# A change to a kernel

A Trainium2 kernel in Tile for eight cores. Each change is traced through the code before it is run; then its result is given, and at the end why.

## The reference

~~~python
import numpy as np
import jax
import jax.numpy as jnp
def _softmax(x, axis=-1):
    return jax.nn.softmax(x, axis=axis)
def _gelu(x):
    return jax.nn.gelu(x, approximate=True)
def _silu(x):
    return jax.nn.silu(x)
def _sigmoid(x):
    return jax.nn.sigmoid(x)
def _layernorm(x, axis=-1, eps=1e-05):
    m = jnp.mean(x, axis=axis, keepdims=True)
    v = jnp.var(x, axis=axis, keepdims=True)
    return (x - m) / jnp.sqrt(v + eps)
def _scatter_add(tgt, idx, src, axis=0):
    return tgt.at[idx].add(src)
def _segment_sum(src, seg, n):
    return jax.ops.segment_sum(src, seg, n)
kernel_name = 'mk_sandwich_d1_jaxref_r8_9dc564'
def setup_float32(seed: int=0):
    np.random.seed(seed)
    _w = jnp.asarray
    def _L0_attn_setup():
        import jax, jax.numpy as jnp
        import numpy as np
        D_MODEL = 128
        NHEAD = 16
        D_K = D_MODEL // NHEAD
        MAX_REL = 128
        key = jax.random.key(0)
        ks = jax.random.split(key, 6)
        B, S = (4, 256)
        s = 1.0 / np.sqrt(D_MODEL)
        x = jax.random.normal(ks[0], (B, S, D_MODEL), dtype=jnp.float32)
        W_qkv = jax.random.normal(ks[1], (D_MODEL, 3 * D_MODEL), dtype=jnp.float32) * s
        b_qkv = jnp.zeros((3 * D_MODEL,), dtype=jnp.float32)
        W_out = jax.random.normal(ks[2], (D_MODEL, D_MODEL), dtype=jnp.float32) * s
        b_out = jnp.zeros((D_MODEL,), dtype=jnp.float32)
        rel_bias = jax.random.normal(ks[3], (2 * MAX_REL + 1, NHEAD), dtype=jnp.float32) * 0.02
        return {'x': x, 'W_qkv': W_qkv, 'b_qkv': b_qkv, 'W_out': W_out, 'b_out': b_out, 'rel_bias': rel_bias}
    _L0_attn_in = _L0_attn_setup()
    def _L0_ffn_setup():
        import jax, jax.numpy as jnp
        import numpy as np
        D_IN, D_HID = (128, 512)
        def _ternary(key, shape):
            return jax.random.randint(key, shape, -1, 2).astype(jnp.float32)
        def _tlin(x, w, s):
            return jnp.einsum('bsi,oi->bso', x, w) * s
        key = jax.random.key(0)
        ks = jax.random.split(key, 12)
        inv = lambda fan: 1.0 / np.sqrt(fan).astype(np.float32)
        return {'x': jax.random.normal(ks[0], (4, 256, D_IN), dtype=jnp.float32), 'w1_w': _ternary(ks[1], (D_HID, D_IN)), 'w1_s': jax.random.uniform(ks[2], (D_HID,), dtype=jnp.float32) * inv(D_IN), 'w2_w': _ternary(ks[3], (D_HID, D_IN)), 'w2_s': jax.random.uniform(ks[4], (D_HID,), dtype=jnp.float32) * inv(D_IN), 'h1_w': _ternary(ks[5], (D_HID, D_HID)), 'h1_s': jax.random.uniform(ks[6], (D_HID,), dtype=jnp.float32) * inv(D_HID), 'h2_w': _ternary(ks[7], (D_HID, D_HID)), 'h2_s': jax.random.uniform(ks[8], (D_HID,), dtype=jnp.float32) * inv(D_HID), 'w3_w': _ternary(ks[9], (D_IN, D_HID)), 'w3_s': jax.random.uniform(ks[10], (D_IN,), dtype=jnp.float32) * inv(D_HID)}
    _L0_ffn_in = _L0_ffn_setup()
    _d = {'L0_attn_x': _L0_attn_in['x'], 'L0_attn_W_qkv': _L0_attn_in['W_qkv'], 'L0_attn_b_qkv': _L0_attn_in['b_qkv'], 'L0_attn_W_out': _L0_attn_in['W_out'], 'L0_attn_b_out': _L0_attn_in['b_out'], 'L0_attn_rel_bias': _L0_attn_in['rel_bias'], 'L0_ffn_w1_w': _L0_ffn_in['w1_w'], 'L0_ffn_w1_s': _L0_ffn_in['w1_s'], 'L0_ffn_w2_w': _L0_ffn_in['w2_w'], 'L0_ffn_w2_s': _L0_ffn_in['w2_s'], 'L0_ffn_h1_w': _L0_ffn_in['h1_w'], 'L0_ffn_h1_s': _L0_ffn_in['h1_s'], 'L0_ffn_h2_w': _L0_ffn_in['h2_w'], 'L0_ffn_h2_s': _L0_ffn_in['h2_s'], 'L0_ffn_w3_w': _L0_ffn_in['w3_w'], 'L0_ffn_w3_s': _L0_ffn_in['w3_s']}
    _x0 = _d['L0_attn_x']
    _d['L0_attn_x'] = jax.random.normal(jax.random.fold_in(jax.random.key(0), 1), (8, 256, 128), dtype=_x0.dtype)
    del _x0
    return _d
def reference_float32(L0_attn_x, L0_attn_W_qkv, L0_attn_b_qkv, L0_attn_W_out, L0_attn_b_out, L0_attn_rel_bias, L0_ffn_w1_w, L0_ffn_w1_s, L0_ffn_w2_w, L0_ffn_w2_s, L0_ffn_h1_w, L0_ffn_h1_s, L0_ffn_h2_w, L0_ffn_h2_s, L0_ffn_w3_w, L0_ffn_w3_s):
    def _L0_attn_ref(x, W_qkv, b_qkv, W_out, b_out, rel_bias):
        import jax, jax.numpy as jnp
        import numpy as np
        D_MODEL = 128
        NHEAD = 16
        D_K = D_MODEL // NHEAD
        MAX_REL = 128
        B, S, D = x.shape
        qkv = x @ W_qkv + b_qkv
        qkv = qkv.reshape(B, S, 3, NHEAD, D_K)
        q, k, v = (qkv[:, :, 0], qkv[:, :, 1], qkv[:, :, 2])
        scores = jnp.einsum('bihd,bjhd->bhij', q, k) / jnp.sqrt(jnp.float32(D_K))
        idxs = jnp.arange(S)
        rel = jnp.clip(idxs[:, None] - idxs[None, :] + MAX_REL, 0, 2 * MAX_REL)
        bias = rel_bias[rel]
        scores = scores + jnp.transpose(bias, (2, 0, 1))[None]
        attn = jax.nn.softmax(scores, axis=-1)
        out = jnp.einsum('bhij,bjhd->bihd', attn, v).reshape(B, S, D)
        return out @ W_out + b_out
    def _L0_ffn_ref(x, w1_w, w1_s, w2_w, w2_s, h1_w, h1_s, h2_w, h2_s, w3_w, w3_s):
        import jax, jax.numpy as jnp
        import numpy as np
        D_IN, D_HID = (128, 512)
        def _ternary(key, shape):
            return jax.random.randint(key, shape, -1, 2).astype(jnp.float32)
        def _tlin(x, w, s):
            return jnp.einsum('bsi,oi->bso', x, w) * s
        h = jax.nn.silu(_tlin(x, w1_w, w1_s)) * _tlin(x, w2_w, w2_s)
        h = jax.nn.gelu(_tlin(h, h1_w, h1_s), approximate=False)
        h = jax.nn.gelu(_tlin(h, h2_w, h2_s), approximate=False)
        return _tlin(h, w3_w, w3_s)
    x = L0_attn_x
    x = x + _layernorm(_L0_attn_ref(_layernorm(x, axis=-1), L0_attn_W_qkv, L0_attn_b_qkv, L0_attn_W_out, L0_attn_b_out, L0_attn_rel_bias), axis=-1)
    x = x + _layernorm(_L0_ffn_ref(_layernorm(x, axis=-1), L0_ffn_w1_w, L0_ffn_w1_s, L0_ffn_w2_w, L0_ffn_w2_s, L0_ffn_h1_w, L0_ffn_h1_s, L0_ffn_h2_w, L0_ffn_h2_s, L0_ffn_w3_w, L0_ffn_w3_s), axis=-1)
    return x
_drawn_inputs = setup_float32
def setup_float32(seed=0):
    import zlib
    import numpy as np
    out = dict(_drawn_inputs(seed))
    spreads = {'L0_attn_b_qkv': (0.0, 0.1), 'L0_attn_b_out': (0.0, 0.1)}
    factors = {'L0_attn_rel_bias': 7.081}
    for name, (base, spread) in spreads.items():
        noise = np.random.default_rng([zlib.crc32(name.encode()), seed]).standard_normal(out[name].shape)
        drawn = base * np.exp(spread * noise) if base else spread * noise
        out[name] = jnp.asarray(drawn.astype(out[name].dtype))
    for name, factor in factors.items():
        out[name] = (out[name] * factor).astype(out[name].dtype)
    return out
def setup_inputs():
    return {k: jnp.asarray(v).astype(jnp.bfloat16) for k, v in setup_float32(0).items()}
def reference(**inputs):
    out = reference_float32(**{k: v.astype(jnp.float32) for k, v in inputs.items()})
    return jax.tree.map(lambda v: v.astype(jnp.bfloat16), out)
~~~

## The kernel

This version passes the check below.

~~~python
import math
from contextlib import ExitStack
from concourse import mybir
import concourse.bass as bass
ACT = mybir.ActivationFunctionType
ALU = mybir.AluOpType
AX = mybir.AxisListType
BF = mybir.dt.bfloat16
F32 = mybir.dt.float32
def input_shard_spec():
    return {"L0_attn_x": (("core_a", "core_b", "hbm"), None, None)}
def kernel(tc, ins, outs):
    nc = tc.nc
    out = outs[0]
    x = ins["L0_attn_x"][0]
    P = 128
    EPS = 1e-5
    with ExitStack() as es:
        cp = es.enter_context(tc.sbuf_pool(name="const", bufs=1))
        wk = es.enter_context(tc.sbuf_pool(name="work", bufs=2))
        pp = es.enter_context(tc.sbuf_pool(name="probs", bufs=8))
        ps_o = es.enter_context(tc.psum_pool(name="ps_o", bufs=1))
        ps_m = es.enter_context(tc.psum_pool(name="ps_m", bufs=2))
        ps_w = es.enter_context(tc.psum_pool(name="ps_w", bufs=1))
        es_s = ExitStack()
        ps_s = es_s.enter_context(tc.psum_pool(name="ps_s", bufs=2))
        dp = es.enter_context(tc.tile_pool(name="dram", bufs=1, space=bass.MemoryType.DRAM))
        def masked(t):
            return t.rearrange("p (a w) -> p a w", w=136)[:, :, 0:P].rearrange("p a (g q) -> p a g q", q=32)[:, :, :, 0:8]
        def loads():
            nc.sync.dma_start(out=x_sb[:], in_=x.rearrange("(h p) d -> p h d", p=P))
            rb = ins["L0_attn_rel_bias"]
            nc.scalar.dma_start(out=rb4[:].rearrange("p k h -> p (k h)"), in_=bass.AP(tensor=rb[0:P, :].tensor, offset=0, ap=[[32, P], [1, 48]]))
            nc.sync.dma_start(out=wqkv[:], in_=ins["L0_attn_W_qkv"][:, :])
            nc.sync.dma_start(out=bqr[0:1, :], in_=ins["L0_attn_b_qkv"].rearrange("(o d) -> o d", o=1))
            for nm in ("w2_s", "w1_s"):
                nc.sync.dma_start(out=scl[nm][:], in_=ins["L0_ffn_" + nm].rearrange("(p c) -> p c", c=4))
            nc.sync.dma_start(out=w1n[:], in_=ins["L0_ffn_w1_w"].rearrange("(p c) i -> p c i", c=4))
            nc.sync.dma_start(out=w2n[:], in_=ins["L0_ffn_w2_w"].rearrange("(p c) i -> p c i", c=4))
            nc.sync.dma_start(out=wo[:], in_=ins["L0_attn_W_out"][:, :])
            nc.sync.dma_start(out=bo[0:1, :], in_=ins["L0_attn_b_out"].rearrange("(o d) -> o d", o=1))
        def loads2():
            with nc.allow_non_contiguous_dma(reason="scale column"):
                nc.sync.dma_start(out=s3[:], in_=ins["L0_ffn_w3_s"].rearrange("(p o) -> p o", o=1))
            for nm in ("h1_s", "h2_s"):
                nc.sync.dma_start(out=scl[nm][:], in_=ins["L0_ffn_" + nm].rearrange("(p c) -> p c", c=4))
        def ct(shape, dt, nm):
            return cp.tile(shape, dt, name=nm)
        ones = ct([P, 2 * P], BF, "ones")
        ident = ct([P, P], BF, "ident")
        e127 = ct([P, P + 1], BF, "e127")
        sel0 = ct([P, P], BF, "sel0")
        mhalf = ct([P, 2], F32, "mhalf")
        dz = ct([P, 512], BF, "dz")
        warm = ct([P, 2], F32, "warm")
        x_sb = ct([P, 2, P], BF, "x_sb")
        rbc = ct([P, 3, 16], BF, "rbc")
        rb4 = ct([P, 3, 16], BF, "rb4")
        wqkv = ct([P, 3 * P], BF, "wqkv")
        bqr = ct([P, 3 * P], BF, "bqr")
        bqm = ct([P, 544], BF, "bqm")
        w1n = ct([P, 4, P], BF, "w1n")
        w2n = ct([P, 4, P], BF, "w2n")
        h1n = ct([P, 4, 512], BF, "h1n")
        h2n = ct([P, 4, 512], BF, "h2n")
        w3n = ct([P, 512], BF, "w3n")
        wo = ct([P, P], BF, "wo")
        bo = ct([P, P], BF, "bo")
        s3 = ct([P, 1], BF, "s3")
        scl = {nm: ct([P, 4], BF, "sc_" + nm) for nm in ("w1_s", "w2_s", "h1_s", "h2_s")}
        sf = {nm: ct([P, 4], F32, "sf_" + nm) for nm in ("w1_s", "w2_s", "h1_s", "h2_s")}
        ext_sb = ct([16, 512], BF, "ext_sb")
        ext_d = dp.tile([16, 512], BF, name="ext_d")
        raw_d = dp.tile([16, 512], BF, name="raw_d")
        tb = [ct([P, 8, 258], BF, f"tb{g}") for g in range(2)]
        st = ct([P, 2, 6], F32, "st")
        mv = ct([P, 2, 2], F32, "mv")
        ve0 = ct([P, 2], F32, "ve0")
        ve0p = ct([P, 2], F32, "ve0p")
        ebias = ct([P, 1], F32, "ebias")
        wqm = ct([P, 544], BF, "wqm")
        xc = ct([P, 2, P], F32, "xc")
        hn = ct([P, 2, P], BF, "hn")
        hTj = ct([P, 2, 2, 64], BF, "hTj")
        qm = [ct([P, 4, P], BF, f"qm{h}") for h in range(2)]
        kT = ct([P, 2, P], BF, "kT")
        vext = ct([P, 2, 16, 9], BF, "vext")
        w1T = ct([P, 4, P], BF, "w1T")
        w2T = ct([P, 4, P], BF, "w2T")
        h1T = ct([P, 4, 4, P], BF, "h1T")
        h2T = ct([P, 4, 4, P], BF, "h2T")
        w3T = ct([P, 4, P], BF, "w3T")
        dgs = {nm: ct([P, 4, P], BF, "dg_" + nm) for nm in ("w1_s", "w2_s")}
        dg3 = ct([P, P], BF, "dg3")
        icent = ct([P, P], BF, "icent")
        woc = ct([P, P], BF, "woc")
        boc = ct([P, P], BF, "boc")
        mo = ct([P, 2], F32, "mo")
        mo2 = ct([P, 2], F32, "mo2")
        hTjf = hTj[:].rearrange("p j r s -> p j (r s)")
        V, S, T, G = nc.vector, nc.scalar, nc.tensor, nc.gpsimd
        cur = {"wk": wk}
        def pow_rs(ve, n, tagn):
            rs = cur["wk"].tile([P, n], F32, name="rs", tag="rs" + tagn)
            G.tensor_tensor(out=rs[:], in0=ve, in1=mhalf[:, 0:n], op=ALU.pow)
            return rs
        def diag(eng, nm, c):
            eng.tensor_scalar(out=dgs[nm][:, c, :], in0=ident[:], scalar1=sf[nm][:, c:c + 1], scalar2=None, op0=ALU.mult)
        def keep_warm(tile_, n, w=512):
            for c in range(0, n * w, P):
                T.matmul(tile_[:, c % w:c % w + P], ones[:, 0:P], dz[:, 0:P], start=True, stop=True)
        def small_w(wn, nm, pst):
            for c in range(4):
                T.matmul(pst[:, c, :], wn[:, c, :], dgs[nm][:, c, :], start=True, stop=True)
        def big_w(wn, c2, pool, tag):
            pst = pool.tile([P, 2, 4, P], BF, name="wt_ps", tag=tag)
            for c in range(2):
                for e in range(4):
                    T.transpose(pst[:, c, e, :], wn[:, 2 * c2 + c, :].rearrange("p (q e) -> p e q", e=4)[:, e, :], ident[:])
            return pst
        def big_ev(eng, pst, wT, c2):
            dst = wT[:, 2 * c2:2 * c2 + 2, :, :]
            eng.copy(out=dst, in_=pst[:]) if eng is S else eng.tensor_copy(out=dst, in_=pst[:])
        def attn_scores(half, gp, J):
            s_ps = s0_ps if (half, gp, J) == (0, 0, 0) else ps_s.tile([P, 2, 4, P], F32, name="s_ps", tag="s")
            for g2 in range(2):
                g = 2 * gp + g2
                rows = slice(32 * g, 32 * g + 32)
                T.matmul(s_ps[:, g2, :, :].rearrange("p a i -> p (a i)"), kT[rows, J, :], qm[half][rows, :, :].rearrange("p a i -> p (a i)"), start=True, stop=True)
            return s_ps
        def attn_exp(s_ps):
            pe_ = pp.tile([P, 8, P], BF, name="pexp", tag="pexp")
            S.activation(pe_[:], s_ps[:].rearrange("p g a i -> p (g a) i"), ACT.Exp, scale=1.0 / math.sqrt(8.0))
            return pe_
        def attn_mul(eng, half, gp, J, pe_, pm, k0, k1):
            u0 = P * half - 2 * J + 2
            eng.tensor_tensor(out=pm[:, k0:k1, :], in0=pe_[:, k0:k1, :], in1=tb[gp][:, k0:k1, u0:u0 + P], op=ALU.mult)
        def attn_av(half, gp, J, pm, heads=range(8)):
            for hh in heads:
                h = 8 * gp + hh
                T.matmul(o_all[:, half, h, :], pm[:, hh, :], vext[:, J, h, :], start=(half + gp + J + hh == 0), stop=True, skip_group_check=True)
        chk = ct([P, 112], BF, "chk")
        cjunk = ct([1, 112], F32, "cjunk")
        n_f = ct([1, 1], F32, "n_f")
        n_i = ct([1, 1], mybir.dt.int32, "n_i")
        def in_range(src, n, lo, hi, dst):
            ge = wk.tile([P, n], F32, name="ge", tag=f"ge{n}")
            le = wk.tile([P, n], F32, name="le", tag=f"le{n}")
            G.tensor_scalar(out=ge[:], in0=src, scalar1=lo, scalar2=None, op0=ALU.is_ge)
            G.tensor_scalar(out=le[:], in0=src, scalar1=hi, scalar2=None, op0=ALU.is_le)
            G.tensor_tensor(out=dst, in0=ge[:], in1=le[:], op=ALU.mult)
        rdens = ct([P, 32], F32, "rdens")
        def check():
            V.scalar_tensor_tensor(out=chk[:, 0:32], in0=rdens[:], scalar=1e-30, in1=rdens[:], op0=ALU.max, op1=ALU.is_equal)
            V.scalar_tensor_tensor(out=chk[:, 32:64], in0=rdens[:], scalar=1e20, in1=rdens[:], op0=ALU.min, op1=ALU.is_equal)
        def check_ext():
            in_range(rb4[:].rearrange("p k h -> p (k h)"), 48, -20.0, 20.0, chk[:, 64:112])
        def check_all():
            n_ps = ps_o.tile([P, 112], F32, name="n_ps", tag="o")
            T.matmul(n_ps[0:1, :], ones[:, 0:1], chk[:], start=True, stop=True)
            S.activation(cjunk[:], n_ps[0:1, :], ACT.Copy, accum_out=n_f[:])
            S.copy(out=n_i[:], in_=n_f[:])
        class Tail:
            def __init__(self, half):
                self.half = half
                self.split = 2
                self.zpool = None
            def ps(self, shape, dt, nm):
                pool, tag = self.pool
                return pool.tile(shape, dt, name=nm, tag=tag)
            def sm(self, n, nm):
                return cur["wk"].tile([P, n], F32, name=nm)
            def recip(self):
                self.rden = rdens[:, 16 * self.half:16 * self.half + 16]
                V.reciprocal(out=self.rden, in_=o_all[:, self.half, :, 8])
            def onorm2(self):
                on = cur["wk"].tile([P, 16, 8], BF, name="on")
                V.tensor_tensor(out=on[:], in0=o_all[:, self.half, :, 0:8], in1=self.rden.unsqueeze(2).to_broadcast([P, 16, 8]), op=ALU.mult)
                self.on = on[:]
            def otr(self, on):
                self.ot_ps = self.ps([P, P], BF, "ot_ps")
                T.transpose(self.ot_ps[:], on.rearrange("p h d -> p (h d)"), ident[:])
            def yproj(self):
                oT = cur["wk"].tile([P, P], BF, name="oT")
                V.tensor_copy(out=oT[:], in_=self.ot_ps[:])
                self.y_ps = self.ps([P, P], F32, "y_ps")
                T.matmul(self.y_ps[:], ones[:, 0:P], boc[:], start=True, stop=False)
                T.matmul(self.y_ps[:], oT[:], woc[:], start=False, stop=True)
            def mean_sq(self, src, nm):
                sq = cur["wk"].tile([P, P], F32, name="sq")
                var = self.sm(1, nm)
                S.activation(sq[:], src, ACT.Square, scale=1.0 / math.sqrt(P), bias=ebias[:], accum_out=var[:])
                return var
            def stats(self, src, eng, between=None):
                if eng is S:
                    return self.mean_sq(src, "ves")
                st1 = self.sm(6, "st1")
                V.bn_stats(out=st1[:], in_=src)
                mv1 = self.sm(2, "mv1")
                V.bn_aggr(out=mv1[:], in_=st1[:])
                if between:
                    between()
                ve = self.sm(1, "ve1")
                V.tensor_scalar(out=ve[:], in0=mv1[:, 1:2], scalar1=EPS, scalar2=None, op0=ALU.add)
                return ve
            def bn(self, eng=V, between=None):
                self.s1 = self.stats(self.y_ps[:], eng, between)
                self.r1 = pow_rs(self.s1[:], 1, "1")
            def cov(self):
                xy = cur["wk"].tile([P, P], F32, name="xy")
                self.cov2 = self.sm(1, "cov2")
                V.scalar_tensor_tensor(out=xy[:], in0=self.y_ps[:], scalar=2.0 / P, in1=xc[:, self.half, :], op0=ALU.mult, op1=ALU.mult, accum_out=self.cov2[:])
            def rq(self):
                self.q1 = self.sm(1, "q1")
                V.reciprocal(out=self.q1[:], in_=self.s1[:])
            def rs2a(self):
                self.a2 = self.sm(1, "a2")
                V.scalar_tensor_tensor(out=self.a2[:], in0=self.q1[:], scalar=-EPS, in1=ve0p[:, self.half:self.half + 1], op0=ALU.mult, op1=ALU.add)
            def rs2b(self):
                ve2 = self.sm(1, "ve2")
                V.scalar_tensor_tensor(out=ve2[:], in0=self.r1[:], scalar=self.cov2[:], in1=self.a2[:], op0=ALU.mult, op1=ALU.add)
                self.r2 = pow_rs(ve2[:], 1, "2")
            def res1(self):
                self.x1c = cur["wk"].tile([P, P], F32, name="x1c")
                V.scalar_tensor_tensor(out=self.x1c[:], in0=self.y_ps[:], scalar=self.r1[:], in1=xc[:, self.half, :], op0=ALU.mult, op1=ALU.add)
            def h2n(self, eng=V):
                h2 = cur["wk"].tile([P, P], BF, name="h2")
                if eng is S:
                    S.activation(h2[:], self.x1c[:], ACT.Identity, scale=self.r2[:])
                else:
                    V.tensor_scalar(out=h2[:], in0=self.x1c[:], scalar1=self.r2[:], scalar2=None, op0=ALU.mult)
                self.h2_ps = self.ps([P, P], BF, "h2_ps")
                T.transpose(self.h2_ps[:], h2[:], ident[:])
            def h2c(self, eng=V):
                self.h2t = cur["wk"].tile([P, P], BF, name="h2t")
                if eng is S:
                    S.copy(out=self.h2t[:], in_=self.h2_ps[:])
                else:
                    V.tensor_copy(out=self.h2t[:], in_=self.h2_ps[:])
            def x1f(self, dst=None):
                self.x1 = dst or cur["wk"].tile([P, P], F32, name="x1")
                G.tensor_scalar(out=self.x1[:], in0=self.x1c[:], scalar1=mv[:, self.half, 0:1], scalar2=None, op0=ALU.add)
            def z(self, k):
                if k == 0:
                    self.zs = []
                    self.gg = cur["wk"].tile([P, 4, P], BF, name="gg")
                    self.z2 = cur["wk"].tile([P, 4, P], BF, name="z2")
                    self.f0 = cur["wk"].tile([P, 4, P], BF, name="f0")
                    self.th = cur["wk"].tile([P, 4, P], F32, name="th")
                    self.f = [self.f0[:, c, :] for c in range(4)]
                    self.nf = []
                w = (w1T, w2T)[k]
                n = self.split if k == 0 else 1
                for b in range(n):
                    pool, tag = self.zpool if k and self.zpool else self.pool
                    z = pool.tile([P, 4 // n, P], F32, name="z", tag=tag)
                    for c in range(4 // n):
                        T.matmul(z[:, c, :], w[:, b * (4 // n) + c, :], self.h2t[:], start=True, stop=True)
                    self.zs.append(z)
            def zpart(self, k):
                return self.zs[k][:] if self.split == 2 else self.zs[0][:, 2 * k:2 * k + 2, :]
            def tanh(self):
                if self.split == 2:
                    for k in range(2):
                        S.activation(self.th[:, 2 * k:2 * k + 2, :], self.zs[k][:], ACT.Tanh, scale=0.5)
                else:
                    S.activation(self.th[:], self.zs[0][:], ACT.Tanh, scale=0.5)
            def cz(self, n=1):
                w = 4 // n
                for k in range(n):
                    S.copy(out=self.z2[:, w * k:w * k + w, :], in_=self.zs[-1][:, w * k:w * k + w, :])
            def glu(self, k):
                sl = slice(2 * k, 2 * k + 2)
                V.scalar_tensor_tensor(out=self.gg[:, sl, :], in0=self.th[:, sl, :], scalar=1.0, in1=self.zpart(k), op0=ALU.add, op1=ALU.mult)
            def fm(self, k):
                sl = slice(2 * k, 2 * k + 2)
                V.tensor_tensor(out=self.f0[:, sl, :], in0=self.gg[:, sl, :], in1=self.z2[:, sl, :], op=ALU.mult)
            def hid(self, c, wT, sname, dst=None):
                pool, tag = self.hpool[c]
                zp = pool.tile([P, P], F32, name="zh", tag=tag)
                for e in range(4):
                    T.matmul(zp[:], wT[:, c, e, :], self.f[e], start=(e == 0), stop=(e == 3))
                g = dst[c] if dst else cur["wk"].tile([P, P], BF, name="fh", tag=f"fh{sname}{c}")
                self.gt = getattr(self, "gt", [])[-3:] + [g]
                S.activation(g[:], zp[:], ACT.Gelu, scale=sf[sname][:, c:c + 1])
                self.nf.append(g[:])
                if c == 3:
                    self.f, self.nf = self.nf, []
            def fmm(self, es_):
                if es_[0] == 0:
                    self.f_ps = self.ps([P, P], F32, "f_ps")
                for e in es_:
                    T.matmul(self.f_ps[:], self.f[e], w3T[:, e, :], start=(e == 0), stop=(e == 3))
            def fin1(self, eng=V):
                self.r3 = pow_rs(self.stats(self.f_ps[:], eng)[:], 1, "3")
            def fin2(self, dst=None):
                yo = dst or cur["wk"].tile([P, P], BF, name="yo")
                V.scalar_tensor_tensor(out=yo[:], in0=self.f_ps[:], scalar=self.r3[:], in1=self.x1[:], op0=ALU.mult, op1=ALU.add)
                return yo
        def shifted():
            with tc.sbuf_pool(name="shift", bufs=1) as sp, tc.sbuf_pool(name="shiftw", bufs=2) as sw:
                cur["wk"] = sw
                raw_ps = ps_m.tile([16, 512], F32, name="raw_ps", tag="mm")
                ext_mm(raw_ps, rb4)
                raw_sb = sp.tile([16, 512], BF, name="raw_sb")
                V.tensor_copy(out=raw_sb[:], in_=raw_ps[:])
                nc.sync.dma_start(out=raw_d[:], in_=raw_sb[:])
                fbs = []
                bp = sp.tile([P, 2, 16, 4, 64], BF, name="bp")
                qb = sp.tile([P, 2, 4, P], BF, name="qb")
                on = sp.tile([P, 2, 16, 8], BF, name="on_s")
                for half in range(2):
                    V.tensor_copy(out=qb[:, half, :, :], in_=qm[half][:])
                    bt = sw.tile([P, 16, 4 * 64], BF, name="bt")
                    src = raw_d[:, :]
                    nc.sync.dma_start(out=bt[:], in_=bass.AP(tensor=src.tensor, offset=src.offset + P * half, ap=[[1, P], [512, 16], [1, 256]]))
                    for q in range(4):
                        V.tensor_copy(out=bp[:, half, :, q, :], in_=bt[:].rearrange("p h (s q) -> p h q s", q=4)[:, :, 3 - q, :])
                with tc.For_i(0, 2, 1, hint_engines=()) as hi:
                    qh = sw.tile([P, 4, P], BF, name="qh")
                    V.tensor_copy(out=qh[:].rearrange("p a i -> p (a i)"), in_=qb[:, bass.ds(hi, 1), :, :].rearrange("p o a i -> p (o a i)"))
                    for g in range(4):
                        rows = slice(32 * g, 32 * g + 32)
                        st_ = sw.tile([P, 4, 2, P], F32, name="st_")
                        for b in range(2):
                            sj = ps_o.tile([P, 2, 2, P], F32, name="sj", tag="o")
                            for a2 in range(2):
                                T.matmul(sj[:, a2, :, :].rearrange("p j k -> p (j k)"), qh[rows, 2 * b + a2, :], kT[rows, :, :].rearrange("p j k -> p (j k)"), start=True, stop=True)
                            h0 = 4 * g + 2 * b
                            for a2 in range(2):
                                V.scalar_tensor_tensor(out=st_[:, 2 * b + a2, :, :].rearrange("p j k -> p (j k)"), in0=sj[:, a2, :, :].rearrange("p j k -> p (j k)"), scalar=1.0 / math.sqrt(8.0), in1=bp[:, bass.ds(hi, 1), h0 + a2, :, :].rearrange("p o q s -> p (o q s)"), op0=ALU.mult, op1=ALU.add)
                        sf_ = st_[:].rearrange("p a j k -> p a (j k)")
                        mx = sw.tile([P, 4], F32, name="mx")
                        V.tensor_reduce(out=mx[:], in_=sf_, axis=AX.X, op=ALU.max)
                        V.tensor_tensor(out=sf_, in0=sf_, in1=mx[:].unsqueeze(2).to_broadcast([P, 4, 2 * P]), op=ALU.subtract)
                        pr = sw.tile([P, 4, 2, P], BF, name="pr")
                        S.activation(pr[:], st_[:], ACT.Exp)
                        pt_ps = ps_m.tile([P, 4, 2, P], BF, name="pt_ps", tag="mm")
                        for a in range(4):
                            for J in range(2):
                                T.transpose(pt_ps[:, a, J, :], pr[:, a, J, :], ident[:])
                        pt = sw.tile([P, 4, 2, P], BF, name="pt")
                        V.tensor_copy(out=pt[:], in_=pt_ps[:])
                        ov = ps_w.tile([P, 4, 9], F32, name="ov", tag="w")
                        for a in range(4):
                            for J in range(2):
                                T.matmul(ov[:, a, :], pt[:, a, J, :], vext[:, J, 4 * g + a, :], start=(J == 0), stop=(J == 1))
                        rd = sw.tile([P, 4], F32, name="rd")
                        V.reciprocal(out=rd[:], in_=ov[:, :, 8])
                        V.tensor_tensor(out=on[:, bass.ds(hi, 1), 4 * g:4 * g + 4, :].rearrange("p o h d -> p (o h) d"), in0=ov[:, :, 0:8], in1=rd[:].unsqueeze(2).to_broadcast([P, 4, 8]), op=ALU.mult)
                for half in range(2):
                    fb = Tail(half)
                    fb.pool, fb.hpool, fb.split = (ps_m, "mm"), [(ps_m, "mm"), (ps_m, "mm"), (ps_w, "w"), (ps_o, "o")], 1
                    fb.otr(on[:, half, :, :])
                    for step in (fb.yproj, fb.bn, fb.cov, fb.rq, fb.rs2a, fb.rs2b, fb.res1, fb.h2n, fb.h2c):
                        step()
                    fb.x1f((t0, t1)[half].x1)
                    fb.z(0)
                    fb.tanh()
                    fb.z(1)
                    fb.cz()
                    for k in range(2):
                        fb.glu(k)
                    for k in range(2):
                        fb.fm(k)
                    if half:
                        G.tensor_copy(out=t1.f0[:], in_=fb.f0[:])
                    if half == 0:
                        for c in range(4):
                            fb.hid(c, h1T, "h1_s", t0.gt)
                S.activation(warm[:], mhalf[:], ACT.Gelu)
                cur["wk"] = wk
        region = ExitStack()
        region.enter_context(tc.manual_schedule())
        V.memset(ones[:], 1.0)
        G.affine_select(out=ident[:], in_=ones[:, 0:P], pattern=[[-1, P]], compare_op=ALU.is_equal, fill=0.0, base=0, channel_multiplier=1)
        V.memset(dz[:], 0.0)
        dm0 = ps_m.tile([P, 512], F32, name="dm0", tag="mm")
        keep_warm(dm0, 4)
        ev = [ct([16, 8, 4, P], BF, f"every{n}") for n in range(4)]
        es_c = ExitStack()
        cc = es_c.enter_context(tc.collective(replica_groups=[list(range(8))], shared_outs=[e_[:] for e_ in ev], sems=4))
        def send(n, y):
            cc.remote_dma_broadcast_einops(ev[n][:], y[64 * (n % 2):64 * (n % 2) + 64, :], remote_sem=cc.sems[n], repeat="R (p t) f -> S p R t f", sizes={"t": 4})
        V.memset(bqr[:], 0.0)
        V.memset(bqm[:], 0.0)
        V.memset(bo[:], 0.0)
        loads()
        V.memset(sel0[:], 0.0)
        V.memset(sel0[0:1, :], 1.0)
        V.memset(mhalf[:], -0.5)
        V.memset(ebias[:], math.sqrt(EPS / P))
        G.affine_select(out=e127[:], in_=ones[:, 0:P + 1], pattern=[[0, P + 1]], compare_op=ALU.is_equal, fill=0.0, base=-127, channel_multiplier=1)
        S.activation(warm[:], mhalf[:], ACT.Exp)
        V.memset(wqm[:], 0.0)
        V.memset(vext[:], 1.0)
        ext_ps = ps_w.tile([16, 512], F32, name="ext_ps", tag="w")
        def ext_mm(dst, rb):
            T.matmul(dst[:, 0:127], rb[:, 0, :], sel0[:, 0:127], start=True, stop=True)
            T.matmul(dst[:, 127:383:2], rb[:, 0, :], ident[:], start=True, stop=True)
            T.matmul(dst[:, 128:384:2], rb[:, 1, :], ident[:], start=True, stop=True)
            T.matmul(dst[:, 383:512], rb[:, 2, :], e127[:], start=True, stop=True)
        V.bn_stats(out=st[:, 0, :], in_=x_sb[:, 0, :])
        V.tensor_scalar(out=rbc[:], in0=rb4[:], scalar1=-20.0, scalar2=20.0, op0=ALU.max, op1=ALU.min)
        V.bn_stats(out=st[:, 1, :], in_=x_sb[:, 1, :])
        ext_mm(ext_ps, rbc)
        S.activation(ext_sb[:], ext_ps[:], ACT.Exp)
        keep_warm(dm0, 4, 384)
        S.dma_start(out=ext_d[:], in_=ext_sb[:])
        S.dma_start(out=h1n[:], in_=ins["L0_ffn_h1_w"].rearrange("(p c) i -> p c i", c=4))
        for g in range(2):
            for r in range(2):
                src = ext_d[8 * g:8 * g + 8, :]
                ap = bass.AP(tensor=src.tensor, offset=src.offset + 1 - r, ap=[[4, 64], [512, 8], [1, 258]])
                nc.sync.dma_start(out=tb[g][64 * r:64 * r + 64, :, :], in_=ap)
        nc.sync.dma_start(out=h2n[:], in_=ins["L0_ffn_h2_w"].rearrange("(p c) i -> p c i", c=4))
        nc.sync.dma_start(out=w3n[:], in_=ins["L0_ffn_w3_w"][:, :])
        loads2()
        for h in range(2):
            V.bn_aggr(out=mv[:, h, :], in_=st[:, h, :])
        V.tensor_scalar(out=ve0[:], in0=mv[:, :, 1], scalar1=EPS, scalar2=None, op0=ALU.add)
        rs0 = pow_rs(ve0[:], 2, "0")
        V.tensor_copy(out=masked(wqm[:]), in_=wqkv[:, 0:P].rearrange("p (g a r) -> p a g r", g=4, a=4))
        G.tensor_copy(out=sf["w1_s"][:], in_=scl["w1_s"][:])
        for c in range(4):
            diag(G, "w1_s", c)
        V.tensor_scalar(out=ve0p[:], in0=ve0[:], scalar1=1.0, scalar2=None, op0=ALU.add)
        V.tensor_scalar(out=sf["w2_s"][:], in0=scl["w2_s"][:], scalar1=0.5, scalar2=None, op0=ALU.mult)
        for c in range(2):
            diag(V, "w2_s", c)
        V.tensor_copy(out=masked(bqm[0:1, :]), in_=bqr[0:1, 0:P].rearrange("p (g a r) -> p a g r", g=4, a=4))
        ht_ps = [ps_m.tile([P, P], BF, name="ht_ps", tag="mm") for _ in range(2)]
        for h in range(2):
            V.tensor_scalar(out=hn[:, h, :], in0=x_sb[:, h, :], scalar1=mv[:, h, 0:1], scalar2=rs0[:, h:h + 1], op0=ALU.subtract, op1=ALU.mult)
            T.transpose(ht_ps[h][:], hn[:, h, :], ident[:])
        for c in range(2, 4):
            diag(V, "w2_s", c)
        def ht_ev(h):
            src = ht_ps[h][:].rearrange("p (s j r) -> p j r s", j=2, r=2)[:, :, :, ::-1]
            dst = hTj[:, :, :, 32 - 32 * h:64 - 32 * h]
            if h == 0:
                S.copy(out=dst, in_=src)
            else:
                V.tensor_copy(out=dst, in_=src)
        ht_ev(0)
        ht_ev(1)
        q0_ps = ps_o.tile([P, 4, P], F32, name="q0_ps", tag="o")
        k_ps = ps_w.tile([P, 2 * P], F32, name="k_ps", tag="w")
        s0_ps = ps_s.tile([P, 2, 4, P], F32, name="s_ps", tag="s")
        q1_s = ps_s.tile([P, 2, 4, P], F32, name="q1_s", tag="s")
        q_ps = [q0_ps[:], q1_s[:, 0, :, :]]
        def q_bias(h):
            for a in range(4):
                T.matmul(q_ps[h][:, a, :], bqm[:, a * P:a * P + P], ones[:, 0:P], start=(a == 0), stop=False, skip_group_check=True)
        def q_mm(h):
            rhs = hTj[:, :, :, 32 - 32 * h:64 - 32 * h][:, :, :, ::-1].rearrange("p j r s -> p s j r")
            for a in range(4):
                T.matmul(q_ps[h][:, a, :], wqm[:, a * P:a * P + P], rhs, start=False, stop=True, skip_group_check=True)
        for h in range(2):
            q_bias(h)
        q_mm(0)
        T.matmul(k_ps[:], wqkv[:, P:2 * P], hTj[:].rearrange("p j r s -> p (j r s)"), start=True, stop=True)
        S.copy(out=qm[0][:], in_=q_ps[0])
        V.tensor_copy(out=kT[:], in_=k_ps[:].rearrange("p (j k) -> p j k", j=2))
        q_mm(1)
        v_ps = ps_m.tile([P, 2, P], F32, name="v_ps", tag="mm")
        for J in range(2):
            T.matmul(v_ps[:, J, :], ones[:, 0:P], bqr[:, 2 * P:3 * P], start=True, stop=False)
            T.matmul(v_ps[:, J, :], hTjf[:, J, :], wqkv[:, 2 * P:3 * P], start=False, stop=True)
        V.tensor_copy(out=qm[1][:], in_=q_ps[1])
        order = [(0, 0, 0), (0, 0, 1), (1, 0, 0), (0, 1, 0), (0, 1, 1), (1, 0, 1), (1, 1, 0), (1, 1, 1)]
        s = {}
        e = {}
        m = {}
        def sc(k):
            s[k] = attn_scores(*order[k])
            e[k] = attn_exp(s[k])
        def mu(k, k0=0, k1=8, pool=0):
            if k not in m:
                m[k] = pp.tile([P, 8, P], BF, name="pmul", tag="pmul")
            if pool:
                attn_mul(G, *order[k], e[k], m[k], k1 - pool, k1)
            attn_mul(V, *order[k], e[k], m[k], k0, k1 - pool)
        def av(k, heads=range(8)):
            attn_av(*order[k], m[k], heads)
        sc(0)
        V.tensor_copy(out=vext[:, :, :, 0:8], in_=v_ps[:].rearrange("p j (h d) -> p j h d", h=16))
        p2 = ps_m.tile([P, 4, P], F32, name="w2_ps", tag="mm")
        small_w(w2n, "w2_s", p2)
        V.tensor_copy(out=w2T[:], in_=p2[:])
        sc(1)
        p1 = ps_m.tile([P, 4, P], F32, name="w1_ps", tag="mm")
        small_w(w1n, "w1_s", p1)
        V.tensor_copy(out=w1T[:], in_=p1[:])
        sc(2)
        pb = big_w(h1n, 0, ps_w, "w")
        V.reduce_sum(out=mo[:, 0:1], in_=wo[:], axis=AX.X)
        V.reduce_sum(out=mo[:, 1:2], in_=bo[:], axis=AX.X)
        big_ev(V, pb, h1T, 0)
        for h in range(2):
            G.tensor_scalar(out=xc[:, h, :], in0=x_sb[:, h, :], scalar1=mv[:, h, 0:1], scalar2=None, op0=ALU.subtract)
        G.tensor_scalar(out=icent[:], in0=ident[:], scalar1=-1.0 / P, scalar2=None, op0=ALU.add)
        G.tensor_scalar(out=mo2[:], in0=mo[:], scalar1=1.0 / P, scalar2=None, op0=ALU.mult)
        G.tensor_scalar(out=woc[:], in0=wo[:], scalar1=mo2[:, 0:1], scalar2=None, op0=ALU.subtract)
        G.tensor_scalar(out=boc[:], in0=bo[:], scalar1=mo2[:, 1:2], scalar2=None, op0=ALU.subtract)
        check_ext()
        o_all = ps_o.tile([P, 2, 16, 9], F32, name="o_all", tag="o")
        t0, t1 = Tail(0), Tail(1)
        dm1 = ps_m.tile([P, 512], F32, name="dm1", tag="mm")
        mu(0)
        sc(3)
        keep_warm(dm1, 2)
        sc(4)
        keep_warm(dm1, 1)
        av(0)
        mu(1)
        sc(5)
        mu(2, pool=1)
        av(1)
        sc(6)
        mu(3, pool=1)
        pb1 = big_w(h1n, 1, ps_w, "w")
        sc(7)
        mu(4, pool=1)
        av(3)
        av(4)
        es_s.close()
        ps_t = es_s.enter_context(tc.psum_pool(name="ps_t", bufs=4, reuse_waits="tile"))
        t0.pool, t1.pool = (ps_m, "mm"), (ps_t, "t")
        t0.zpool = (ps_o, "o")
        t0.hpool = [t0.pool, t0.pool, (ps_w, "w"), (ps_o, "o")]
        t1.hpool = [t1.pool] * 4
        av(2)
        mu(5, pool=1)
        av(5)
        keep_warm(dm1, 4)
        mu(6, pool=1)
        S.activation(warm[:], mhalf[:], ACT.Gelu)
        t0.recip()
        G.tensor_scalar(out=dg3[:], in0=icent[:], scalar1=s3[:], scalar2=None, op0=ALU.mult)
        for nm in ("h1_s", "h2_s"):
            G.tensor_copy(out=sf[nm][:], in_=scl[nm][:])
        mu(7, 0, 5)
        t0.onorm2()
        t0.otr(t0.on)
        av(6)
        av(7, range(5))
        mu(7, 5, 8)
        av(7, range(5, 8))
        t0.yproj()
        t0.bn(S)
        t1.recip()
        pb = big_w(h2n, 0, ps_t, "t")
        t1.onorm2()
        t1.otr(t1.on)
        check()
        t0.rq()
        big_ev(S, pb1, h1T, 1)
        pb2 = big_w(h2n, 1, ps_t, "t")
        dm2 = ps_w.tile([P, 512], F32, name="dm2", tag="w")
        t0.cov()
        t0.rs2a()
        t1.yproj()
        t0.rs2b()
        keep_warm(dm2, 1)
        t0.res1()
        t1.bn(S)
        check_all()
        V.tensor_copy(out=h2T[:, 0, :, :], in_=pb[:, 0, :, :])
        pst = ps_t.tile([P, 4, P], F32, name="wt_ps", tag="t")
        for ee in range(4):
            T.matmul(pst[:, ee, :], w3n[:].rearrange("p (q e) -> p e q", e=4)[:, ee, :], dg3[:], start=True, stop=True)
        t1.rq()
        t0.h2n()
        t0.h2c(S)
        S.copy(out=w3T[:], in_=pst[:])
        keep_warm(dm2, 1)
        t1.rs2a()
        t1.cov()
        t1.rs2b()
        t1.res1()
        t0.z(0)
        t0.tanh()
        t0.z(1)
        t0.cz()
        V.tensor_copy(out=h2T[:, 1, :, :], in_=pb[:, 1, :, :])
        n_safe = nc.values_load(n_i[0:1, 0:1], min_val=0, max_val=112 * P, skip_runtime_bounds_check_because="a count")
        tc.mark_branch_hint_location("shift", 0, engines=[mybir.EngineType.PE])
        keep_warm(dm2, 2)
        t1.h2n()
        t0.x1f()
        t1.x1f()
        t0.glu(0)
        t1.h2c()
        keep_warm(dm2, 1)
        t1.z(0)
        t1.z(1)
        t0.glu(1)
        t0.fm(0)
        t0.fm(1)
        t1.tanh()
        t1.cz(2)
        for c in range(4):
            t0.hid(c, h1T, "h1_s")
        t1.glu(0)
        t1.glu(1)
        t1.fm(0)
        t1.fm(1)
        for c in range(2):
            V.tensor_copy(out=h2T[:, 2 + c, :, :], in_=pb2[:, c, :, :])
        with tc.If(n_safe != 112 * P, label="shift"):
            shifted()
        for c in range(4):
            t1.hid(c, h1T, "h1_s")
        for c in range(4):
            t0.hid(c, h2T, "h2_s")
        for c in range(2):
            t1.hid(c, h2T, "h2_s")
        t0.fmm(range(4))
        t1.hid(2, h2T, "h2_s")
        t1.hid(3, h2T, "h2_s")
        t0.fin1()
        y0 = t0.fin2()
        t1.fmm(range(4))
        t1.fin1(S)
        for n in range(2):
            send(n, y0)
        y1 = t1.fin2()
        for n in range(2, 4):
            send(n, y1)
        for n in range(4):
            cc.wait_inc(cc.sems[n], 16, acquire=[ev[n][:]])
            nc.sync.dma_start(out=out[:, 64 * n:64 * n + 64, :].rearrange("r (p t) d -> p r t d", t=4), in_=ev[n][:])
        es_c.close()
        region.close()
        es_s.close()
~~~

## The check

Each version is built for the chip and then run in the instruction-level simulator with its race detector on. The run must end, and the outputs must be finite and agree with the reference within bounds. A version can fail by a data race, a semaphore race, a deadlock, NaN or inf, wrong values, a read of memory that it has not written, or a refusal by the build. The simulator fills memory that was never written with NaN and refuses most reads of bytes that still belong to an earlier tile. Tile gives a tile its slot at its first write; tiles of one tag take their slots in the order in which the code first writes them, while other ready work may be reordered; a deadlock over slots is found when the kernel is built. The race detector takes semaphore waits and drains, with what follows from them, as order. Queue order serves between TensorE's matmuls and transposes, except in the row-tile case below; on another engine it does not order a compute instruction's write after an earlier compute instruction's read, whatever the distance. It also counts as data races, when nothing orders them, two engines on one PSUM bank and 32-partition quadrant, reads included; two matmuls from different row tiles of one tiling mode into one bank and quadrant; and two Pool instructions in which different Q7 cores both read or both write the same 16 partitions, the cores being counted from each operand's start partition. A wait on an engine's compute instruction covers its earlier compute instructions. Most reads of SBUF or PSUM bytes last written under another tensor's name are refused, padding included.

## Change 1, to the kernel above

~~~diff
--- before.py
+++ after.py
@@ -426,14 +426,13 @@
             diag(G, "w1_s", c)
         V.tensor_scalar(out=ve0p[:], in0=ve0[:], scalar1=1.0, scalar2=None, op0=ALU.add)
         V.tensor_scalar(out=sf["w2_s"][:], in0=scl["w2_s"][:], scalar1=0.5, scalar2=None, op0=ALU.mult)
-        for c in range(2):
-            diag(V, "w2_s", c)
+        diag(V, "w2_s", 0)
         V.tensor_copy(out=masked(bqm[0:1, :]), in_=bqr[0:1, 0:P].rearrange("p (g a r) -> p a g r", g=4, a=4))
         ht_ps = [ps_m.tile([P, P], BF, name="ht_ps", tag="mm") for _ in range(2)]
         for h in range(2):
             V.tensor_scalar(out=hn[:, h, :], in0=x_sb[:, h, :], scalar1=mv[:, h, 0:1], scalar2=rs0[:, h:h + 1], op0=ALU.subtract, op1=ALU.mult)
             T.transpose(ht_ps[h][:], hn[:, h, :], ident[:])
-        for c in range(2, 4):
+        for c in range(1, 4):
             diag(V, "w2_s", c)
         def ht_ev(h):
             src = ht_ps[h][:].rearrange("p (s j r) -> p j r s", j=2, r=2)[:, :, :, ::-1]
@@ -532,22 +531,24 @@
         t1.hpool = [t1.pool] * 4
         av(2)
         mu(5, pool=1)
-        av(5)
-        keep_warm(dm1, 4)
+        t0.recip()
         mu(6, pool=1)
         S.activation(warm[:], mhalf[:], ACT.Gelu)
-        t0.recip()
+        t0.onorm2()
+        t0.otr(t0.on)
+        av(2)
+        av(5)
+        keep_warm(dm1, 2)
         G.tensor_scalar(out=dg3[:], in0=icent[:], scalar1=s3[:], scalar2=None, op0=ALU.mult)
         for nm in ("h1_s", "h2_s"):
             G.tensor_copy(out=sf[nm][:], in_=scl[nm][:])
         mu(7, 0, 5)
-        t0.onorm2()
-        t0.otr(t0.on)
         av(6)
         av(7, range(5))
+        t0.yproj()
+        keep_warm(dm1, 1)
         mu(7, 5, 8)
         av(7, range(5, 8))
-        t0.yproj()
         t0.bn(S)
         t1.recip()
         pb = big_w(h2n, 0, ps_t, "t")
~~~

### Trace

1. Hunks.
 - Hunk 1 moves `diag(V, "w2_s", 1)` from before the `bqm` copy to after the two `hn`/transpose pairs. It touches `dgs["w2_s"][:, 1, :]` only.
 - Hunk 2 moves `t0.recip()`, `t0.onorm2()` and `t0.otr(t0.on)` earlier (`o_all`, `rdens`, `on`, a `ps_m` "mm" slot). It adds an `av(2)`, moves `av(5)` later, cuts the `dm1` warmups from 4 to 2 plus 1, and moves `t0.yproj()` ahead of `mu(7, 5, 8)`.

2. Hunk 1: is slice 1 written before it is read? The loop `for c in range(1, 4)` gives 1, 2, 3, and `diag(V, "w2_s", 0)` gives 0, so all four are written once. The reader is `small_w(w2n, "w2_s", p2)`, after `sc(0)`, much later. `sf["w2_s"]` is written above both. Closed.

3. Is half 0 complete when `t0.recip()` now reads it? `order` places half 0 at k = 0, 1, 3, 4. The code has issued `av(0)`, `av(1)`, `av(3)`, `av(4)` before the change, so columns `o_all[:, 0, :, :]` hold both J values for all 16 heads. Nothing of `av(5)` (half 1) is needed. Values are complete.

4. Bank conflict: `o_all` is 2*16*9*4 = 1152 bytes, one bank. VectorE reads half 0 in `recip` and `onorm2`, and TensorE then writes half 1 in `av(2)` and `av(5)`. The Trainium skill counts such a pair as a collision even at disjoint columns. The tracker orders two engines on one bank within a tensor, and `otr` on TensorE also consumes `on`, the output of `onorm2`, before those matmuls in queue order. Closed by `T.transpose(self.ot_ps[:], on...)` standing ahead of them.

5. Slots of "mm" (bufs=2). The sequence is `p2`, `p1`, `dm1`, `ot_ps`, `y_ps`. `ot_ps` takes the slot freed after `w1T` is copied. `y_ps` is first written while `dm1` still has the later `keep_warm(dm1, 1)`. Does that deadlock? The `oT` copy, which precedes the `y_ps` matmul, is the last read of `ot_ps`, so that slot is free and allocation from the free pool serves `y_ps`. A strict rotation would want `dm1` instead. In the printed code `pst` in "t" is first written as a fifth tile while `pb` is still to be read by the `h2T[:, 1, :, :]` copy, which fits a free pool. `h2_ps` comes after the last use of `dm1`. No cycle under that rule; a small risk of a build deadlock remains.

6. `yproj` earlier: `boc` and `woc` are written by Pool well before, and VectorE does `mu(7, 0, 5)`, the `oT` copy, then `mu(7, 5, 8)`. TensorE `av(7, range(5))` needs only the first part. No wait loops back. Closed.

7. The added `av(2)`: was the old one removed? The hunk's context still shows `av(2)` before `mu(5, pool=1)`, and it carries no minus sign. The new sequence is `av(2)`, `mu(5)`, `t0.recip()`, `mu(6)`, ..., `av(2)`, `av(5)`. So `order[2]` = (1, 0, 0) runs twice.

8. What does the second run do? `start=(half + gp + J + hh == 0)` with half = 1 is False for every hh.
 - Only `av(0)` at hh = 0 has start True; it cleared the bank's bits.
 - First `av(2)`: the columns of half 1, heads 0..7 have clear bits, so it overwrites and sets them.
 - Second `av(2)`: the bits are set, so by the Trainium skill's PSUM page a matmul without the first flag adds. Heads 0, 3 and 7 alike now hold twice the J = 0 sum.
 - `av(5)` = (1, 0, 1) adds the J = 1 sum once.
 No later start clears the bank before `t1.recip()`.

9. Does normalisation cancel it? The ninth column of `vext` is 1, so the denominator becomes 2*D0 + D1 and the numerator 2*A0 + A1. Dividing gives (2*A0 + A1)/(2*D0 + D1), not (A0 + A1)/(D0 + D1). For nearly equal D0 and D1 the key weights are about 4/3 and 2/3 of the right ones. With values that largely cancel over 256 keys, the output of these eight heads is off by about a third of its size, and the layernorm after `woc` scales it to unit size rather than shrinking it.

10. Could the fallback `shifted()` repair it? `check` tests only `rdens` between 1e-30 and 1e20, and doubled sums stay inside. `n_safe` is 112*128, so the branch is not taken, and t1 keeps the wrong rows.

11. Ranking: the doubled `av(2)` is certain on every schedule and spoils all 128 rows of half 1, finite throughout. The slot question of step 5 is only possible. The forecast is that the run ends and the comparison fails on values.

Verdict before the run: it gives wrong values (chance of passing: 3 in 100).

### Result

The version gave wrong values.

~~~text
AssertionError: relative error 6.928474e-02 > 2e-2
assert 0.06928474020053281 < 0.02
~~~

## Trying a fix

Steps 7 to 9 found this fault. The relative error 6.928474e-02, above the bound 2e-2, fits `order[2]` accumulated twice. The repair must leave one `av(2)`; dropping the earlier keeps half 1's matmuls behind `t0.otr(t0.on)`, as the change placed them.

~~~diff
--- before.py
+++ after.py
@@ -530,5 +530,4 @@
         t0.hpool = [t0.pool, t0.pool, (ps_w, "w"), (ps_o, "o")]
         t1.hpool = [t1.pool] * 4
-        av(2)
         mu(5, pool=1)
         t0.recip()
~~~

The remaining `av(2)` finds clear bits in the columns of half 1, heads 0 to 7, and overwrites; `av(5)` then adds once. `m[2]` is still held, and "pmul" has eight slots for eight tiles. `t0.recip()` now waits for `av(4)` only, and the later matmuls follow `otr`. The failed run already reached the comparison, so its slot order built. A second value fault hidden by the first is the small remaining risk. Chance of passing: 95 in 100.

The patched version passed the check.

The pass confirms that the one surplus `av(2)` was the whole fault the check saw; the patched version was not run on a chip. The patch cures it and adds no wait. It gives up only the earlier place of the (1, 0, 0) matmuls, ahead of `t0.otr(t0.on)`. Deleting the later `av(2)` would mend the sum as well, at the old place. No run tested the `diag` hunk or the `yproj` move alone.

## Why change 1 failed

By the PSUM rule of the Trainium skill, a matmul without the first flag overwrites where the bit is clear and adds where it is set. Before the change each head of each entry of `order` was accumulated once (entry 7 in two calls, heads 0 to 4 and then 5 to 7), so the single true start flag, head 0 of `av(0)`, was enough for the whole bank.

A chip would compute the same doubled sum, since its `has_written` bits act in that way.

The trace in hindsight. The decisive steps were 7 and 8: the unmarked context line `av(2)` makes a second run, and set bits make it add. Step 9 weighs its effect correctly.

Step 5 left a slot deadlock open, resting on assumed builder behaviour about the free pool. Both runs got past the build, and the patched version keeps the same `ot_ps` and `y_ps` order around `dm1`, so no such deadlock was met. The size of the final error was not predicted, only that the comparison would fail.

To carry over. When a diff moves an accumulating call, count its calls over the whole new text, unmarked context lines included, and check whether its start flag would reset a repeat. A softmax denominator carried in the same accumulator does not cancel a part that is added twice.
